# Latent-attention layer followed by a capacity-limited top-8 mixture of experts

A Trainium2 kernel in raw Bass, and a series of changes to it. Each change is traced through the code, then its result is given.

The kernel normalises the rows, builds keys, values and router choices, and then forms queries, attention and expert products with hand-placed semaphores between five engine streams. Queries are made in 64 steps, 16 for each of four batches, with step `g` using PSUM bank `m % 4`, buffer `QR[m % 4]` and scratch `RT[m % 2]`. PE's `project` fills the bank, DVE's `rotate` and ACT's `nope` read it, Pool's `rope` adds the two rotary products, and PE's `q_t` transposes the result into banks 4 to 7. ACT's `q_high` and DVE's `q_low` then split the transposed queries into two half-precision parts. The counts `s_proj`, `s_ropa`, `s_nope`, `s_rope`, `s_qt`, `s_qhi` and `s_qlo` each rise by one per step and order the engines.

## The inputs

The reference program's inputs, by name, type and shape:

~~~text
L0_attn_h: float32 [4, 512, 256]
L0_attn_w_q_a: float32 [256, 192]
L0_attn_g_q_a: float32 [192]
L0_attn_w_q_b: float32 [192, 3072]
L0_attn_w_kv_a: float32 [256, 128]
L0_attn_g_kv_a: float32 [64]
L0_attn_w_kv_b: float32 [64, 4096]
L0_attn_w_o: float32 [2048, 256]
L0_ffn_router_w: float32 [64, 256]
L0_ffn_w_gate: float32 [64, 256, 96]
L0_ffn_w_up: float32 [64, 256, 96]
L0_ffn_w_down: float32 [64, 96, 256]
~~~

## The kernel

This version passes the check below. Parts that the changes do not touch are left out, as marked.

~~~python
from contextlib import ExitStack
import concourse.bass as bass
from concourse import mybir
ALU = mybir.AluOpType
ACT = mybir.ActivationFunctionType
AX = mybir.AxisListType
F32 = mybir.dt.float32
F16 = mybir.dt.float16
BF16 = mybir.dt.bfloat16
U32 = mybir.dt.uint32
P = 128
B, S, H = 4, 512, 256
T = B * S
NH, NOPE, ROPE, VD = 16, 128, 64, 128
RQ, RK = 192, 64
E, TOPK, F, CAP = 64, 8, 96, 64
NB = T // P
QB = S // P
HP = NH // 2
NC = H // P
SCALE = float((NOPE + ROPE) ** -0.5)
LN_EPS, RMS_EPS = 1e-5, 1e-6
W_KV, W_RT, W_W = RQ, RQ + RK + ROPE, RQ + RK + ROPE + E
A_DUP, A_KV, A_PE, A_RT, A_W = RQ, RQ + 64, RQ + 64 + RK, RQ + 64 + RK + ROPE, RQ + 64 + RK + ROPE + E
R_WT, R_W = H, H + E
MROWS = T + CAP
C_COS, C_SIN, C_ID, C_KEY, C_OFF, C_SLOT, C_MASK, C_W = 0, 256, 512, 640, 656, 658, 659, 787
IORDER = [3, 2, 1, 0]
UNITS = B * QB
PAIRS = E // 2
ROUNDS = 9
# ... lines 32 to 49 left out
def mla_moe_kernel(nc, h, w_q_a, g_q_a, w_q_b, w_kv_a, g_kv_a, w_kv_b, w_o, router_w, w_gate, w_up,
# ... lines 51 to 53 left out
    rows_d = nc.dram_tensor("token_rows", [T + CAP, R_W], F32, kind="Internal").ap()
    first_d = nc.dram_tensor("first_tokens", [E, CAP], F32, kind="Internal").ap()
    moe_d = nc.dram_tensor("moe_sums", [2 * MROWS, H], F32, kind="Internal").ap()
    with ExitStack() as ctx:
        def sb(name, shape, dt):
            return ctx.enter_context(nc.sbuf_tensor(name, shape, dt))
        def sem(name):
            return ctx.enter_context(nc.semaphore(name))
        qreg = sb("queries", [P, B * HP * 2 * 2 * S], F16)
        Q = qreg[:, :].rearrange("p (b h s l q) -> p b h s l q", b=B, h=HP, s=2, l=2)
        KT = sb("keys_t", [P, 2, T], F16)
        V = sb("values", [P, NB, RK], F32)
        WVO = sb("w_values_out", [P, 2, HP, H], F16)
# ... lines 67 to 70 left out
        KM = sb("first_of_halves", [P, 8 * ROUNDS + CAP], F32)
        EIGHT = sb("eight_keys", [P, 8], F32)
        K64 = sb("first_of_all", [E, CAP], F32)
        KX = sb("first_by_slot", [P, PAIRS], F32)
        ROWNO = sb("slot_rows", [P, PAIRS], F32)
        EMPTY = sb("slot_empty", [P, PAIRS], F32)
# ... lines 77 to 79 left out
        def room(n):
            a = early[:, at[0]:at[0] + n]
            at[0] += n
            return a
# ... lines 84 to 87 left out
        WKV = room(NH * 256).rearrange("p (h n) -> p h n", h=NH)
        WO = room(NH * H).rearrange("p (h n) -> p h n", h=NH)
        AL = room(NB * A_W).rearrange("p (j n) -> p j n", n=A_W)
        wa_at = at[0]
        WA = room(NC * W_W).rearrange("p (c n) -> p c n", c=NC)
# ... lines 93 to 107 left out
        WT = [KT[:, n, :].bitcast(F32)[:, 0:320] for n in range(2)]
        LR, SEL, EX = (x_sb.rearrange("p j n -> p (j n)")[:, i * NB * E:(i + 1) * NB * E]
                            .rearrange("p (j e) -> p j e", e=E) for i in range(3))
        SELK = LR.rearrange("p (j a) e -> p j a e", a=2)
        assert wa_at + NC * W_W + H >= wa_at + T // 2 and wa_at >= 3 * HP * 2 * S
        KEYT = early[:, wa_at:wa_at + T // 2]
        ROPA, ROPB = (xnT[:, 0, i * NB * E:(i + 1) * NB * E].rearrange("p (j e) -> p j e", e=E) for i in range(2))
        KR = xnT[:, 1, :].rearrange("p (j n) -> p j n", n=P)
# ... lines 116 to 118 left out
        WCOL = [wcol[:, n:n + 1] for n in range(2)]
        idx = sb("indices", [P, 8], U32)
        at[0] = 0
        def lot(n):
            a = work[:, at[0]:at[0] + n]
            at[0] += n
            return a
        WC0 = lot(2 * NH * P // 2).bitcast(F16).rearrange("p (l n) -> p l n", l=2)
        WC1 = lot(NH * P // 2).bitcast(F16)
        QA = lot(4 * T // 2).bitcast(F16).rearrange("p (k t) -> p k t", k=4)
        QR = [lot(512).rearrange("p (h n) -> p h n", h=4) for _ in range(2)]
        RT = [lot(256).rearrange("p (h n) -> p h n", h=4) for _ in range(2)]
        rows_at = at[0]
        ROWS = lot(NB * R_W).rearrange("p (j n) -> p j n", n=R_W)
        at[0] = 0
        PR = [lot(2 * S).rearrange("p (s k) -> p s k", s=2) for _ in range(4)]
        PT = [lot(2 * S).rearrange("p (s k) -> p s k", s=2) for _ in range(2)]
        XB = [xb0[:, :], lot(R_W)]
        Y = [lot(H) for _ in range(2)]
        XBT = lot(H).rearrange("p (c n) -> p c n", c=NC)
        EG, D1, RG, GR, HM = (lot(F) for _ in range(5))
        HMT = lot(P)
        assert at[0] <= rows_at
        at[0] = rows_at
        QR += [work[:, rows_at + 3840 + 512 * n:rows_at + 4352 + 512 * n].rearrange("p (h n) -> p h n", h=4)
               for n in range(2)]
        WGU = []
        WD = []
        for _ in range(4):
            WGU.append(lot(2 * 2 * NC * F).rearrange("p (e g n) -> p e g n", e=2, g=2))
            WD.append(lot(2 * H).rearrange("p (e n) -> p e n", e=2))
        at[0] = 0
        MA, MB, XR, OUT = ([lot(H) for _ in range(4)] for _ in range(4))
        nmax = small[:, 0:8].rearrange("p (g s) -> p g s", s=2)
        sums = small[:, 8:16].rearrange("p (g s) -> p g s", s=2)
        rinv = small[:, 16:24].rearrange("p (g s) -> p g s", s=2)
        bank = ctx.enter_context(nc.psum_tensor("psum", [P, 8, 512], F32))
        s_cst, s_wa, s_g, s_whead, s_wo = (sem(n) for n in ("s_cst", "s_wa", "s_g", "s_whead", "s_wo"))
        s_x = [sem(f"s_x{g}") for g in range(QB)]
        s_zrow, s_rowsd, s_moe0 = sem("s_zrow"), sem("s_rowsd"), sem("s_moe0")
        s_dv, s_dvr = sem("s_dve_step"), sem("s_dve_route")
        s_var, s_sd, s_xn, s_xt, s_xte = (sem(n) for n in ("s_var", "s_sd", "s_xn", "s_xt", "s_xte"))
        s_rt, s_rte, s_a, s_al, s_ssq = (sem(n) for n in ("s_rt", "s_rte", "s_a", "s_al", "s_ssq"))
        s_kss, s_rv, s_rsd, s_rr, s_qan = (sem(n) for n in ("s_kss", "s_rv", "s_rsd", "s_rr", "s_qan"))
        s_cb, s_wt, s_wte, s_cmb, s_vo = (sem(n) for n in ("s_cb", "s_wt", "s_wte", "s_cmb", "s_vo"))
        s_hic, s_loc, s_hivo, s_lovo, s_pehi, s_pelo = (
            sem(n) for n in ("s_hic", "s_loc", "s_hivo", "s_lovo", "s_pehi", "s_pelo"))
        s_warm = sem("s_warm")
        s_ropk, s_den, s_rowsw = sem("s_ropk"), sem("s_den"), sem("s_rowsw")
        s_v, s_kr, s_kt, s_khi, s_klo = (sem(n) for n in ("s_v", "s_kr", "s_kt", "s_khi", "s_klo"))
        s_qa, s_qahi, s_qalo = sem("s_qa"), sem("s_qahi"), sem("s_qalo")
        s_sub, s_ex, s_sel, s_selk, s_selt, s_key = (
            sem(n) for n in ("s_sub", "s_ex", "s_sel", "s_selk", "s_selt", "s_key"))
        s_tk, s_first, s_firstd, s_kx, s_no = (sem(n) for n in ("s_tk", "s_first", "s_firstd", "s_kx", "s_no"))
        s_proj, s_ropa, s_rope, s_nope, s_qt, s_qhi, s_qlo = (
            sem(n) for n in ("s_proj", "s_ropa", "s_rope", "s_nope", "s_qt", "s_qhi", "s_qlo"))
        s_sc, s_max, s_exp, s_rin = (sem(n) for n in ("s_sc", "s_max", "s_exp", "s_rin"))
        s_nrm = [sem(f"s_nrm{s}") for s in range(2)]
        s_pt = [sem(f"s_pt{s}") for s in range(2)]
        s_pte = [sem(f"s_pte{s}") for s in range(2)]
        s_pv, s_ohi, s_olo = sem("s_pv"), sem("s_ohi"), sem("s_olo")
        s_w = [sem(f"s_w{q}") for q in range(4)]
        s_xb = [sem(f"s_xb{q}") for q in range(2)]
        s_wc = [sem(f"s_wc{q}") for q in range(2)]
        s_f, s_xbt, s_eg, s_hd, s_hm, s_hmt, s_y, s_add = (
            sem(n) for n in ("s_f", "s_xbt", "s_eg", "s_hd", "s_hm", "s_hmt", "s_y", "s_add"))
        s_base, s_bl, s_fin, s_o = sem("s_base"), [sem(f"s_bl{n}") for n in range(4)], sem("s_fin"), sem("s_o")
        s_out = [sem(f"s_out{n}") for n in range(4)]
        block = ctx.enter_context(nc.Block())
        def unit(u):
            return u // QB, IORDER[u % QB]
        def heads(a, n=NH):
            return a.rearrange("p (h n) -> p h n", h=n)
        def after(eng, semaphore, value):
            if not isinstance(value, int) or value > 0:
                eng.wait_ge(semaphore, value)
        def one(i):
            return bass.ds(i, 1)
        @block.sync
        def _(sp):
            sp.dma_start(cst[:, :], consts[:, 0:C_MASK]).then_inc(s_cst, 16)
            sp.dma_start(late_c, consts[:, C_MASK:C_W]).then_inc(s_cst, 16)
            for g in range(QB):
                sp.dma_start(x_sb[:, 4 * g:4 * g + 4, :], x_d[:, 4 * g:4 * g + 4, :]).then_inc(s_x[g], 16)
            sp.dma_start(WQ0.rearrange("p h n -> p (h n)"), w_q_b[0:P, :]).then_inc(s_whead, 16)
            sp.dma_start(WQ1.rearrange("p h n -> p (h n)")[0:RQ - P, :], w_q_b[P:RQ, :]).then_inc(s_whead, 16)
            sp.dma_start(WKV.rearrange("p h n -> p (h n)")[0:RK, :], w_kv_b).then_inc(s_whead, 16)
            sp.dma_start(WO, w_o.rearrange("(h v) n -> v h n", v=VD)).then_inc(s_wo, 16)
            sp.wait_ge(s_zrow, 1)
            sp.dma_start(rows_d[T:T + CAP, :], zrow[0:CAP, :]).then_inc(s_rowsd, 16)
            sp.dma_start(moe_d.rearrange("(a p) n -> p a n", p=P),
                         zrow[:, 0:H].unsqueeze(1).broadcast_to([P, 2 * MROWS // P, H])).then_inc(s_moe0, 16)
            rows_v = rows_d[0:T, :].rearrange("(j p) n -> p j n", p=P)
            sp.wait_ge(s_xn, QB)
            sp.dma_start(rows_v[:, :, 0:H], ROWS[:, :, 0:H]).then_inc(s_rowsd, 16)
            sp.wait_ge(s_rowsw, 1)
            sp.dma_start(rows_v[:, :, R_WT:R_W], ROWS[:, :, R_WT:R_W]).then_inc(s_rowsd, 16)
            def slot_weights(k, n, p):
                sp.wait_ge(s_xb[k], n * 16)
                for e in range(2):
                    r = slice(e * CAP, (e + 1) * CAP)
                    sp.dma_start(WCOL[k][r, :], XB[k][r, bass.ds(p * 2 + (R_WT + e), 1)],
                                 allow_slow_non_contiguous=True).then_inc(s_wc[k], 16)
            def load_weights(q, p):
                for g, w in enumerate((w_gate, w_up)):
                    sp.dma_start(WGU[q][:, :, g, :],
                                 w[bass.ds(p * 2, 2), :, :].rearrange("e (p c) f -> p e (c f)", c=NC))\
                        .then_inc(s_w[q], 16)
                sp.dma_start(WD[q][0:F, :, :], w_down[bass.ds(p * 2, 2), :, :].rearrange("e f n -> f e n"))\
                    .then_inc(s_w[q], 16)
# ... lines 229 to 237 left out
            slot_weights(0, 1, 0)
            sp.wait_ge(s_qt, 4 * NB)
            load_weights(3, 3)
            slot_weights(1, 1, 1)
            def refill(hp, last):
                for q in range(4):
                    p = hp * 4 + q
                    if not last or q < 2:
                        sp.wait_ge(s_y, p + 1)
                        slot_weights(q % 2, hp * 2 + q // 2 + 2, p + 2)
                    if not last:
                        sp.wait_ge(s_f, p * 4 + 4)
                        load_weights(q, p + 4)
# ... lines 251 to 257 left out
            def load_base(n, j):
                sp.dma_start(XR[n], x_d[:, one(j), :].rearrange("p a n -> p (a n)")).then_inc(s_bl[n], 16)
                for dst, a in ((MA, 0), (MB, 1)):
                    sp.dma_start(dst[n], moe_v[a][:, one(j), :].rearrange("p a n -> p (a n)")).then_inc(s_bl[n], 16)
            def store(n, j):
                sp.wait_ge(s_o, j + 1)
                sp.dma_start(out_d[:, one(j), :].rearrange("p a n -> p (a n)"), OUT[n]).then_inc(s_out[n], 16)
# ... lines 265 to 275 left out
        def _(pool):
# ... lines 277 to 281 left out
            pool.wait_ge(s_al, NB)
            pool.tensor_tensor(ROPA.rearrange("p (b i) n -> p b i n", i=QB), kpe, cosk, ALU.mult).then_inc(s_ropk, 1)
            for n in range(2):
                o = 32 * n
                pool.tensor_tensor(ROPB.rearrange("p (b i) n -> p b i n", i=QB)[:, :, :, o:o + 32],
                                   kpe[:, :, :, 32 - o:64 - o], sink[:, :, :, o:o + 32], ALU.mult).then_inc(s_ropk, 1)
            pool.wait_ge(s_ropk, 3)
            pool.tensor_tensor(KR[:, :, RK:P], ROPA, ROPB, ALU.add).then_inc(s_kr, 1)
            pool.wait_ge(s_rr, 1)
            for j in range(NB):
                pool.tensor_scalar(AL[:, j, 0:A_KV], AL[:, j, 0:A_KV], rr[:, 0, j:j + 1], 1.0, ALU.mult,
                                   ALU.mult).then_inc(s_qan, 1)
            pool.wait_ge(s_sel, 1)
            for n in range(2):
                a = slice(8 * n, 8 * n + 8)
                pool.tensor_tensor(SELK[:, :, n, :], SEL[:, a, :], cst[:, C_KEY + 8 * n:C_KEY + 8 * n + 8].unsqueeze(2)
                                   .broadcast_to([P, 8, E]), ALU.mult).then_inc(s_selk, 1)
            pool.wait_ge(s_den, 1)
            pool.tensor_tensor(ROWS[:, :, R_WT:R_W], EX, den[:, 0, :].unsqueeze(2).broadcast_to([P, NB, E]),
                               ALU.mult).then_inc(s_rowsw, 1)
            def meet(cell):
                pool.tensor_tensor(small[0:1, 32 + cell:33 + cell], cst[0:1, 0:1], cst[0:1, 0:1], ALU.add)
            def fetch(q, p):
                pool.wait_ge(s_no, p + 1)
                after(pool, s_y, p - 1)
                meet(8 + q)
                pool.indirect_dma_start(XB[q % 2], None, rows_d,
                                        bass.IndirectOffsetOnAxis(idx[:, 2 * q:2 * q + 1], 0),
                                        bounds_check=T + CAP - 1).then_inc(s_xb[q % 2], 16)
            def norm(g, u):
                _, i = unit(u % UNITS)
                nk = (i + 1) * P
                pool.wait_ge(s_rin, g + 1)
                meet(u % 4)
                for s in range(2):
                    t = PR[u % 4][:, s, 0:nk]
                    pool.tensor_scalar(t, t, rinv[:, u % 4, s:s + 1], 1.0, ALU.mult, ALU.mult).then_inc(s_nrm[s], 1)
            def add_rows(q, p):
                pool.wait_ge(s_y, p + 1)
                after(pool, s_add, p * 16)
                meet(4 + q)
                pool.indirect_dma_start(moe_d, bass.IndirectOffsetOnAxis(idx[:, 2 * q + 1:2 * q + 2], 0), Y[q % 2], None,
                                        bounds_check=2 * MROWS - 1, compute_op=ALU.add).then_inc(s_add, 16)
            def rope(g, m):
                pool.wait_ge(s_ropa, g + 1)
                qr = QR[m % 4][:, :, 64:P]
                pool.tensor_tensor(qr, qr, RT[m % 2], ALU.add).then_inc(s_rope, 1)
            with pool.Fori(0, B) as b:
                for m in range(16):
                    rope(b * 16 + m, m)
            pool.wait_ge(s_rowsd, 48)
            fetch(0, 0)
            pool.wait_ge(s_qt, 4 * NB)
            fetch(1, 1)
            pool.wait_ge(s_moe0, 16)
            for u in range(2):
                norm(u, u)
            def step(hp, last):
                for u in range(UNITS):
                    g = hp * UNITS + u
                    q = u // 4
                    if not last or u + 2 < UNITS:
                        norm(g + 2, u + 2)
                    if u % 4 == 0 and not (last and q == 3) and not (isinstance(hp, int) and hp == 0 and q == 0):
                        fetch((q + 1) % 4, hp * 4 + q + 1)
                    if u % 4 == 3:
                        add_rows(u // 4, hp * 4 + u // 4)
# ... lines 349 to 352 left out
            def base(n, b):
                pool.wait_ge(s_bl[n], b * 48 + 48)
                pool.tensor_tensor(XR[n], XR[n], MA[n], ALU.add).then_inc(s_base, 1)
                pool.wait_ge(s_base, (b * 4 + n) * 2 + 1)
                pool.tensor_tensor(XR[n], XR[n], MB[n], ALU.add).then_inc(s_base, 1)
# ... lines 358 to 361 left out
        def _(act):
# ... lines 363 to 367 left out
            act.activation(small[:, 40:41], small[:, 40:41], ACT.Sqrt)
            act.dma_start(gq[:, 0:1], g_q_a[0:P].unsqueeze(1)).then_inc(s_g, 16)
            act.dma_start(gq[0:RQ - P, 1:2], g_q_a[P:RQ].unsqueeze(1)).then_inc(s_g, 16)
            act.dma_start(gkv, g_kv_a.unsqueeze(0).broadcast_to([P, RK])).then_inc(s_g, 16)
            for g in range(QB):
                act.wait_ge(s_var, g + 1)
# ... lines 374 to 378 left out
            def xt_out(g):
                for c in range(NC):
                    act.wait_ge(s_xt, g * NC + c + 1)
                    act.activation(xnT[:, c, g * S:(g + 1) * S], bank[:, c, :], ACT.Copy).then_inc(s_xte, 1)
            def first_out(j):
                act.wait_ge(s_a, j + 1)
                act.activation(AL[:, j, 0:RQ], bank[:, 2 + j % 2, 0:RQ], ACT.Copy)
                act.activation(AL[:, j, A_DUP:A_W], bank[:, 2 + j % 2, P:W_W], ACT.Copy).then_inc(s_al, 1)
                act.wait_ge(s_al, j + 1)
                if j >= 1:
                    act.wait_ge(s_ssq, j)
                act.activation(sq_junk, AL[:, j, 0:RQ], ACT.Square, accum_out=ssq[:, 0, j:j + 1]).then_inc(s_ssq, 1)
# ... lines 391 to 399 left out
            for hd in range(NH + 1):
                if hd < NH:
                    act.wait_ge(s_wt, hd + 1)
                    if hd >= 2:
                        act.wait_ge(s_vo, hd - 1)
                    act.activation(WT[hd % 2], bank[:, 4 + hd % 2, 0:320], ACT.Copy).then_inc(s_wte, 1)
                if hd >= 2 and hd % 2 == 0:
                    act.wait_ge(s_vo, hd)
                    n = hd // 2 - 1
                    act.activation(WVO[:, 0, n, :], bank[:, (2 + n) % 4, 0:H], ACT.Copy).then_inc(s_hivo, 1)
                if hd == 4:
                    act.wait_ge(s_whead, 48)
                    act.activation(heads(WC0[:, 0, :])[:, :, 64:P], WQ0[:, :, NOPE:RQ], ACT.Copy,
                                   scale=gs[:, 0:1]).then_inc(s_pehi, 1)
                    act.activation(heads(WC1)[0:64, :, 64:P], WQ1[0:64, :, NOPE:RQ], ACT.Copy,
                                   scale=gs[0:64, 1:2]).then_inc(s_pehi, 1)
                if hd == 7:
                    act.wait_ge(s_sub, 1)
                    act.activation(EX, EX, ACT.Exp).then_inc(s_ex, 1)
                if hd >= 8 and hd % 8 == 0:
                    n = hd // 8 - 1
                    act.wait_ge(s_cmb, n + 1)
                    act.activation(heads(WC0[:, 0, :])[:, 8 * n:8 * n + 8, 0:64], heads(bank[:, 6, :], 8), ACT.Copy,
                                   scale=gs[:, 0:1]).then_inc(s_hic, 1)
                    act.activation(heads(WC1)[0:64, 8 * n:8 * n + 8, 0:64], heads(bank[0:64, 7, :], 8), ACT.Copy,
                                   scale=gs[0:64, 1:2]).then_inc(s_hic, 1)
            act.wait_ge(s_v, 1)
            act.activation(KR[:, :, 0:RK], V[:, :, :], ACT.Copy).then_inc(s_kr, 1)
            for g in range(QB):
                act.wait_ge(s_kt, g + 1)
                act.activation(KT[:, 0, g * S:(g + 1) * S], bank[:, g, :], ACT.Copy).then_inc(s_khi, 1)
            for g in range(QB):
                for c in range(2):
                    n = 2 * g + c
                    act.wait_ge(s_qa, n + 1)
                    act.activation(QA[:, 2 * c, g * S:(g + 1) * S], bank[:, n % 4, :], ACT.Copy).then_inc(s_qahi, 1)
            act.wait_ge(s_selt, 1)
            act.activation(KEYT, bank[:, 4:6, :].rearrange("p a n -> p (a n)"), ACT.Copy).then_inc(s_key, 1)
            def nope(g, m):
                act.wait_ge(s_ropa, g + 1)
                act.activation(QR[m % 4][:, :, 0:64], bank[:, m % 4, :].rearrange("p (h n) -> p h n", h=4)[:, :, 0:64],
                               ACT.Copy).then_inc(s_nope, 1)
            def q_high(g, b, m):
                act.wait_ge(s_qt, g + 1)
                n, cols = m % 4, slice((m // 4) * P, (m // 4 + 1) * P)
                act.activation(Q[:, one(b), 2 * n:2 * n + 2, :, 0, cols].rearrange("p a h s q -> p (a h s) q"),
                               bank[:, 4 + n, :].rearrange("p (h q) -> p h q", h=4), ACT.Copy).then_inc(s_qhi, 1)
            def queries(b, last):
                for m in range(16):
                    g = b * 16 + m
                    if not last or m + 1 < 16:
                        nope(g + 1, m + 1)
                    q_high(g, b, m)
            act.wait_ge(s_moe0, 16)
            act.wait_ge(s_rowsw, 1)
            nope(0, 0)
            queries(0, False)
            with act.Fori(1, B - 1) as b:
                queries(b, False)
            act.wait_ge(s_tk, 3 * ROUNDS)
            queries(B - 1, True)
            def exps(g, u):
                _, i = unit(u % UNITS)
                nk = (i + 1) * P
                act.wait_ge(s_max, g + 1)
                for s in range(2):
                    ins = act.activation(PR[u % 4][:, s, 0:nk], bank[:, 2 * (u % 2) + s, 0:nk], ACT.Exp,
                                         bias=nmax[:, u % 4, s:s + 1], accum_out=sums[:, u % 4, s:s + 1])
                ins.then_inc(s_exp, 1)
            def pt_out(g, u):
                _, i = unit(u % UNITS)
                nk = (i + 1) * P
                act.wait_ge(s_pt[1], g + 1)
                act.activation(PT[u % 2][:, 1, 0:nk], bank[:, 5, 0:nk], ACT.Copy).then_inc(s_pte[1], 1)
            def o_high(g, hp, u):
                b, i = unit(u)
                act.wait_ge(s_pv, g + 1)
                act.activation(Q[:, b, one(hp), 0, 0, i * P:(i + 1) * P].rearrange("p a q -> p (a q)"),
                               bank[:, 6, 0:P], ACT.Copy).then_inc(s_ohi, 1)
            def experts(g, hp, u):
                q, f = u // 4, u % 4
                p = hp * 4 + q
                if f == 0:
                    act.wait_ge(s_f, g + 1)
                    act.activation(XBT.rearrange("p c n -> p (c n)"), bank[:, 7, 0:H], ACT.Copy).then_inc(s_xbt, 1)
                if f == 1:
                    act.wait_ge(s_f, g + 1)
                    act.activation(EG, bank[:, 7, 0:F], ACT.Exp, scale=-1.0).then_inc(s_eg, 1)
                if f == 2:
                    act.wait_ge(s_f, g + 1)
                    act.activation(HMT[0:F, :], bank[0:F, 7, 0:P], ACT.Copy).then_inc(s_hmt, 1)
            act.wait_ge(s_qt, 4 * NB)
            for u in range(2):
                exps(u, u)
            pt_out(0, 0)
            def attend(hp, last):
                for u in range(UNITS):
                    g = hp * UNITS + u
# ... lines 498 to 510 left out
        def _(dve):
            step = [0]
            def link(ins):
                step[0] += 1
                ins.then_inc(s_dv, 1)
                dve.wait_ge(s_dv, step[0])
            dve.wait_ge(s_cst, 32)
            dve.tensor_copy(identb[:, :], ident).then_inc(s_cb, 1)
            dve.tensor_copy(maskb[:, :], late_c[:, 0:P]).then_inc(s_cb, 1)
            def statistics(g):
                dve.wait_ge(s_x[g], 16)
# ... lines 522 to 529 left out
            def rsqrt(y, root, v, t):
                link(dve.reciprocal(y, root))
                link(dve.tensor_tensor(t, y, y, ALU.mult))
                link(dve.tensor_tensor(t, t, v, ALU.mult))
                link(dve.tensor_scalar(t, t, -0.5, 1.5, ALU.mult, ALU.add))
                return dve.tensor_tensor(y, y, t, ALU.mult)
            def normalise(g):
                dve.wait_ge(s_sd, g + 1)
                a = slice(4 * g, 4 * g + 4)
                link(rsqrt(rs[:, a], sd[:, a], ve[:, a], nt[:, a]))
                for j in range(4 * g, 4 * g + 4):
                    ins = dve.tensor_scalar(ROWS[:, j, 0:H], x_sb[:, j, :], mv[:, j, 0:1], rs[:, j:j + 1],
                                            ALU.subtract, ALU.mult)
                ins.then_inc(s_xn, 1)
# ... lines 544 to 548 left out
            dve.wait_ge(s_g, 48)
            dve.tensor_scalar(gs[:, 0:1], gq[:, 0:1], SCALE, None, ALU.mult).then_inc(s_cb, 1)
            dve.tensor_scalar(gs[0:64, 1:2], gq[0:64, 1:2], SCALE, None, ALU.mult).then_inc(s_cb, 1)
            for j in range(NB):
                dve.wait_ge(s_al, j + 1)
# ... lines 554 to 558 left out
            dve.wait_ge(s_ssq, NB)
            dve.tensor_scalar(rv[:, 0, :], ssq[:, 0, :], 1.0 / RQ, RMS_EPS, ALU.mult, ALU.add).then_inc(s_rv, 1)
            dve.tensor_scalar(rv[:, 1, :], ssq[:, 1, :], 1.0 / RK, RMS_EPS, ALU.mult, ALU.add).then_inc(s_rv, 1)
            for j in range(NB):
                ins = dve.match_replace(LR[:, j, :], M8[:, j, :], AL[:, j, A_RT:A_W], -3e38)
# ... lines 564 to 572 left out
            dve.tensor_tensor(SEL, LR, logits, ALU.not_equal).then_inc(s_sel, 1)
            dve.tensor_tensor(EX, logits, M8[:, :, 0:1].broadcast_to([P, NB, E]), ALU.subtract).then_inc(s_sub, 1)
            def low_scaled(dst, src, scale, high):
                return dve.scalar_tensor_tensor(out=dst, in0=src, scalar=scale, in1=high, op0=ALU.mult,
                                                op1=ALU.subtract)
            def values_out_low(n):
                dve.wait_ge(s_hivo, n + 1)
                dve.tensor_tensor(WVO[:, 1, n, :], bank[:, (2 + n) % 4, 0:H], WVO[:, 0, n, :], ALU.subtract)\
                    .then_inc(s_lovo, 1)
            def combined_low(m):
                a = slice(8 * m, 8 * m + 8)
                dve.wait_ge(s_hic, 2 * m + 2)
                low_scaled(heads(WC0[:, 1, :])[:, a, 0:64], heads(bank[:, 6, :], 8), gs[:, 0:1],
                           heads(WC0[:, 0, :])[:, a, 0:64]).then_inc(s_loc, 1)
                low_scaled(heads(WC1)[64:P, a, 0:64], heads(bank[0:64, 7, :], 8), gs[0:64, 1:2],
                           heads(WC1)[0:64, a, 0:64]).then_inc(s_loc, 1)
# ... lines 589 to 599 left out
            link(dve.tensor_reduce(den[:, 0, :], EX, AX.X, ALU.add))
            link(dve.tensor_tensor(EX, EX, SEL, ALU.mult))
            values_out_low(5)
            link(dve.tensor_reduce(den[:, 1, :], EX, AX.X, ALU.add))
            link(dve.scalar_tensor_tensor(out=den[:, 2, :], in0=den[:, 0, :], scalar=1e-20, in1=den[:, 1, :],
                                          op0=ALU.mult, op1=ALU.add))
            dve.reciprocal(den[:, 0, :], den[:, 2, :]).then_inc(s_den, 1)
            values_out_low(6)
            values_out_low(7)
            combined_low(1)
            for g in range(QB):
                dve.wait_ge(s_khi, g + 1)
                cols = slice(g * S, (g + 1) * S)
                dve.tensor_tensor(KT[:, 1, cols], bank[:, g, :], KT[:, 0, cols], ALU.subtract).then_inc(s_klo, 1)
            for g in range(QB):
                for c in range(2):
                    n = 2 * g + c
                    dve.wait_ge(s_qahi, n + 1)
                    cols = slice(g * S, (g + 1) * S)
                    dve.tensor_tensor(QA[:, 2 * c + 1, cols], bank[:, n % 4, :], QA[:, 2 * c, cols],
                                      ALU.subtract).then_inc(s_qalo, 1)
            def rotate(g, m):
                i = (m // 4) % QB
                pe = heads(bank[:, m % 4, :], 4)[:, :, 64:P]
                qr, tmp = QR[m % 4], RT[m % 2]
                cos, sin = (cst[:, c + i * 64:c + (i + 1) * 64].unsqueeze(1).broadcast_to([P, 4, ROPE])
                            for c in (C_COS, C_SIN))
                halves = "p h (a n) -> p h a n"
                dve.wait_ge(s_proj, g + 1)
                after(dve, s_qt, g - 3)
                after(dve, s_rope, g - 1)
                dve.tensor_tensor(qr[:, :, 64:P], pe, cos, ALU.mult)
                dve.tensor_tensor(tmp.rearrange(halves, a=2), pe.rearrange(halves, a=2)[:, :, ::-1, :],
                                  sin.rearrange(halves, a=2), ALU.mult).then_inc(s_ropa, 1)
            def q_low(g, b, m):
                dve.wait_ge(s_qhi, g + 1)
                n, cols = m % 4, slice((m // 4) * P, (m // 4 + 1) * P)
                q = [Q[:, one(b), 2 * n:2 * n + 2, :, l, cols].rearrange("p a h s q -> p (a h s) q") for l in range(2)]
                dve.tensor_tensor(q[1], heads(bank[:, 4 + n, :], 4), q[0], ALU.subtract).then_inc(s_qlo, 1)
            def first_of_halves(n, half):
                after(dve, s_tk, 3 * n + half)
                dve.tensor_copy(small[0:1, 48 + half:49 + half], cst[0:1, 0:1])
                if half == 0:
                    dve.max(EIGHT[:, :], KEYT).then_inc(s_tk, 1)
                else:
                    dve.match_replace(KEYT, EIGHT[:, :], KEYT, 0.0).then_inc(s_tk, 1)
                    dve.tensor_copy(KM[:, bass.ds(n * 8, 8)], EIGHT[:, :]).then_inc(s_tk, 1)
            def first_of_all(n):
                if n == 0:
                    dve.wait_ge(s_tk, 3 * ROUNDS)
                    dve.tensor_copy(KM[0:E, 8 * ROUNDS:], KM[E:P, 0:CAP]).then_inc(s_tk, 1)
                dve.wait_ge(s_tk, 3 * ROUNDS + 1 + n)
                dve.max(K64[:, 8 * n:8 * n + 8], KM[0:E, :]).then_inc(s_first, 1)
                if n < 7:
                    dve.wait_ge(s_first, n + 1)
                    dve.match_replace(KM[0:E, :], K64[:, 8 * n:8 * n + 8], KM[0:E, :], 0.0).then_inc(s_tk, 1)
            def row_numbers():
                dve.wait_ge(s_kx, 32)
                dve.tensor_scalar(EMPTY[:, :], KX[:, :], 0.0, cst[:, C_SLOT:C_SLOT + 1], ALU.is_equal, ALU.mult)
                link(dve.tensor_scalar(ROWNO[:, :], KX[:, :], -1.0, float(T), ALU.mult, ALU.add))
                link(dve.tensor_tensor(ROWNO[:, :], ROWNO[:, :], EMPTY[:, :], ALU.add))
            def indices(q, p):
                after(dve, s_add, (p - 3) * 16)
                dve.tensor_tensor(idx[:, 2 * q:2 * q + 2], ROWNO[:, one(p)].broadcast_to([P, 2]),
                                  cst[:, C_OFF:C_OFF + 2], ALU.add).then_inc(s_no, 1)
            def queries(b, last):
                for m in range(16):
                    g = b * 16 + m
                    if not last or m + 1 < 16:
                        rotate(g + 1, m + 1)
                    if m > 0:
                        q_low(g - 1, b, m - 1)
                    if not last and m % 5 in (1, 3):
                        first_of_halves(b * 3 + m // 5, m % 5 // 2)
                    if last and m < 8:
                        first_of_all(m)
                    if last and m == 14:
                        row_numbers()
                        for q in range(2):
                            indices(q, q)
                q_low(b * 16 + 15, b, 15)
# ... lines 681 to 687 left out
            def row_max(g, u):
                _, i = unit(u % UNITS)
                dve.wait_ge(s_sc, g + 1)
                x = 2 * (u % 2)
                dve.tensor_reduce(nmax[:, u % 4, :], bank[:, x:x + 2, 0:(i + 1) * P], AX.X, ALU.max, negate=True)\
                    .then_inc(s_max, 1)
            def recip(g, u):
                dve.wait_ge(s_exp, g + 1)
                dve.reciprocal(rinv[:, u % 4, :], sums[:, u % 4, :]).then_inc(s_rin, 1)
            def pt_out(g, u):
                _, i = unit(u % UNITS)
                nk = (i + 1) * P
                dve.wait_ge(s_pt[0], g + 1)
                dve.tensor_copy(PT[u % 2][:, 0, 0:nk], bank[:, 4, 0:nk]).then_inc(s_pte[0], 1)
            def o_low(g, hp, u):
                b, i = unit(u)
                dve.wait_ge(s_ohi, g + 1)
                o = [Q[:, b, one(hp), 0, l, i * P:(i + 1) * P].rearrange("p a q -> p (a q)") for l in range(2)]
                dve.tensor_tensor(o[1], bank[:, 6, 0:P], o[0], ALU.subtract).then_inc(s_olo, 1)
            def experts(g, hp, u, last):
                q, f = u // 4, u % 4
                p = hp * 4 + q
# ... lines 710 to 713 left out
                if f == 1:
# ... lines 715 to 718 left out
                    dve.wait_ge(s_hd, p * 3 + 2)
                    dve.tensor_tensor(GR, bank[:, 7, 0:F], RG, ALU.mult).then_inc(s_hd, 1)
                    dve.wait_ge(s_hd, p * 3 + 3)
                    dve.tensor_tensor(HM, bank[:, 7, F:2 * F], GR, ALU.mult).then_inc(s_hm, 1)
                if f == 3:
                    dve.wait_ge(s_f, g + 1)
                    dve.wait_ge(s_wc[q % 2], (hp * 2 + q // 2) * 32 + 32)
                    dve.tensor_scalar(Y[q % 2], bank[:, 7, 0:H], WCOL[q % 2], None, ALU.mult).then_inc(s_y, 1)
            for u in range(3):
                row_max(u, u)
                if u < 2:
                    recip(u, u)
            pt_out(0, 0)
            def attend(hp, last):
                for u in range(UNITS):
                    g = hp * UNITS + u
# ... lines 735 to 748 left out
            def finish(b, n):
                j = b * 4 + n
                dve.wait_ge(s_fin, j + 1)
                dve.wait_ge(s_base, j * 2 + 2)
                after(dve, s_out[n], b * 16)
                dve.tensor_tensor(OUT[n], bank[:, n, 0:H], XR[n], ALU.add).then_inc(s_o, 1)
# ... lines 755 to 760 left out
        def _(pe):
            pe.wait_ge(s_cst, 32)
            pe.wait_ge(s_wa, 48)
            for c in range(NC):
                ins = pe.transpose(bank[:, 2, c * E:(c + 1) * E], rt_row[0:E, c * P:(c + 1) * P], ident[0:E, 0:E])
            ins.then_inc(s_rt, 1)
            def x_t(g):
                pe.wait_ge(s_xn, g + 1)
                for c in range(NC):
                    if g >= 1:
                        pe.wait_ge(s_xte, (g - 1) * NC + c + 1)
                    for n in range(4):
                        ins = pe.transpose(bank[:, c, n * P:(n + 1) * P], ROWS[:, 4 * g + n, c * P:(c + 1) * P], ident)
                    ins.then_inc(s_xt, 1)
            def first(j):
                pe.wait_ge(s_xte, (j // 4 + 1) * NC)
                if j >= 2:
                    pe.wait_ge(s_al, j - 1)
                for c in range(NC):
                    ins = pe.matmul(bank[:, 2 + j % 2, 0:W_W], xnT[:, c, j * P:(j + 1) * P], WA[:, c, :],
                                    start=(c == 0), stop=(c == NC - 1))
                ins.then_inc(s_a, 1)
# ... lines 783 to 791 left out
            def head_t(hd):
                if hd >= 2:
                    pe.wait_ge(s_wte, hd - 1)
                o = bank[:, 4 + hd % 2, :]
                pe.transpose(o[:, 0:P], WQ0[:, hd, 0:NOPE], ident)
                pe.transpose(o[:, P:RQ], WQ1[0:64, hd, 0:NOPE], ident[0:64, 0:64])
                pe.transpose(o[:, RQ:256], WKV[0:64, hd, 0:NOPE], ident[0:64, 0:64])
                pe.transpose(o[:, 256:320], WKV[0:64, hd, NOPE:256], ident[0:64, 0:64]).then_inc(s_wt, 1)
# ... lines 800 to 827 left out
            for g in range(QB):
                for c in range(2):
                    m = 2 * g + c
                    if m < 4:
                        pe.wait_ge(s_klo, m + 1)
                    else:
                        pe.wait_ge(s_qalo, m - 3)
                    for n in range(4):
                        a0 = 0 if c == 0 else P
                        ins = pe.transpose(bank[:, m % 4, n * P:(n + 1) * P], AL[:, 4 * g + n, a0:a0 + P], ident)
                    ins.then_inc(s_qa, 1)
# ... lines 839 to 843 left out
            ins.then_inc(s_selt, 1)
            def project(g, b, m):
                j = b * 4 + m // 4
                n = m % 4
                after(pe, s_nope, g - 3)
                w = [WC0[:, 0, n * S:(n + 1) * S], WC0[:, 1, n * S:(n + 1) * S], WC1[:, n * S:(n + 1) * S]]
                for k, (a, c) in enumerate(((0, 0), (0, 1), (1, 0), (2, 2), (3, 2))):
                    x = QA[:, a, bass.ds(j * P, P)]
                    ins = pe.matmul(bank[:, n, :], x, w[c], start=(k == 0), stop=(k == 4))
                ins.then_inc(s_proj, 1)
            def q_t(g, m):
                pe.wait_ge(s_rope, g + 1)
                pe.wait_ge(s_nope, g + 1)
                after(pe, s_qlo, g - 3)
                for k in range(4):
                    ins = pe.transpose(bank[:, 4 + m % 4, k * P:(k + 1) * P], QR[m % 4][:, k, :], ident)
                ins.then_inc(s_qt, 1)
            def queries(b, last):
                for m in range(16):
                    g = b * 16 + m
                    if not last or m + 2 < 16:
                        project(g + 2, b if m + 2 < 16 else b + 1, (m + 2) % 16)
                    q_t(g, m)
            pe.wait_ge(s_klo, QB)
            pe.wait_ge(s_qalo, 2 * QB)
            pe.wait_ge(s_loc, 4)
            pe.wait_ge(s_pelo, 2)
            project(0, 0, 0)
            project(1, 0, 1)
            queries(0, False)
            with pe.Fori(1, B - 1) as b:
                queries(b, False)
            queries(B - 1, True)
            def scores(g, hp, u):
                b, i = unit(u)
                nk = (i + 1) * P
                after(pe, s_exp, g - 1)
                for s in range(2):
                    o = bank[:, 2 * (u % 2) + s, :]
                    q = [Q[:, b, one(hp), s, l, i * P:nk].rearrange("p a q -> p (a q)") for l in range(2)]
                    k = [KT[:, l, b * S:b * S + nk] for l in range(2)]
                    pe.matmul(o[:, 0:nk], q[0], k[0], start=True, stop=False)
# ... lines 886 to 889 left out
            def probs_t(g, u):
                _, i = unit(u)
                for s in range(2):
                    pe.wait_ge(s_nrm[s], g + 1)
                    after(pe, s_pte[s], g)
                    for k in range(i + 1):
                        ins = pe.transpose(bank[:, 4 + s, k * P:(k + 1) * P], PR[u % 4][:, s, k * P:(k + 1) * P], ident)
                    ins.then_inc(s_pt[s], 1)
# ... lines 898 to 934 left out
            pe.wait_ge(s_cb, 2)
            pe.wait_ge(s_nope, 4 * NB)
            pe.wait_ge(s_qlo, 4 * NB)
            for u in range(3):
                scores(u, 0, u)
            probs_t(0, 0)
            def attend(hp, last):
                for u in range(UNITS):
                    g = hp * UNITS + u
# ... lines 944 to 953 left out
            def project_out(b, n):
                after(pe, s_o, b * 4 + n - 3)
                for hp in range(HP):
                    o = [Q[:, one(b), hp, 0, l, n * P:(n + 1) * P].rearrange("p a q -> p (a q)") for l in range(2)]
                    for k, (x, w) in enumerate(((0, 0), (0, 1), (1, 0))):
                        ins = pe.matmul(bank[:, n, 0:H], o[x], WVO[:, w, hp, :], start=(hp == 0 and k == 0),
                                        stop=(hp == HP - 1 and k == 2))
                ins.then_inc(s_fin, 1)
# ... lines 962 to 968 left out
_INS = ['L0_attn_h', 'L0_attn_w_q_a', 'L0_attn_g_q_a', 'L0_attn_w_q_b', 'L0_attn_w_kv_a', 'L0_attn_g_kv_a',
        'L0_attn_w_kv_b', 'L0_attn_w_o', 'L0_ffn_router_w', 'L0_ffn_w_gate', 'L0_ffn_w_up', 'L0_ffn_w_down']
_OUTS = [((B, S, H), 'float32')]
def kernel(**inputs):
# ... lines 973 to 978 left out
    for name in _INS:
        a = _np.ascontiguousarray(inputs[name])
        arrays[f"in_{name}_dram"] = a
        args.append(nc.dram_tensor(f"in_{name}_dram", a.shape, _mybir.dt.from_np(a.dtype), kind="ExternalInput").ap())
    arrays["constants_dram"] = table()
    args.append(nc.dram_tensor("constants_dram", (P, C_W), F32, kind="ExternalInput").ap())
    for i, (shape, dtype) in enumerate(_OUTS):
        dt = _mybir.dt.from_np(_np.dtype(dtype))
        args.append(nc.dram_tensor(f"out_{i}_dram", shape, dt, kind="ExternalOutput").ap())
# ... lines 988 to 992 left out
~~~

## The check

Each version is built for the chip and then run in the instruction-level simulator with its race detector on. The run must end, and the outputs must be finite and agree with the reference within bounds. A version can fail by a data race (a PSUM bank conflict among them), a semaphore race, a deadlock, NaN or inf, wrong values, a read of memory that it has not written, or a refusal by the build. The simulator fills memory that was never written with NaN and refuses most reads of bytes that still belong to an earlier tile.

## Change 1, to the kernel above

~~~diff
--- before.py
+++ after.py
@@ -853,7 +853,6 @@
                 ins.then_inc(s_proj, 1)
             def q_t(g, m):
                 pe.wait_ge(s_rope, g + 1)
-                pe.wait_ge(s_nope, g + 1)
                 after(pe, s_qlo, g - 3)
                 for k in range(4):
                     ins = pe.transpose(bank[:, 4 + m % 4, k * P:(k + 1) * P], QR[m % 4][:, k, :], ident)
~~~

The change removes `pe.wait_ge(s_nope, g + 1)` from `q_t`, so the transposes there wait only on `s_rope` and `s_qlo`. Two things are to be checked: whether `nope`'s write of columns 0:64 of `QR[m % 4]` is complete before `q_t` reads them, and whether `project` writes `bank[:, n, :]` only after `nope` and `rotate` have read that bank's previous contents.

`nope(g, m)` on ACT waits with `act.wait_ge(s_ropa, g + 1)`, copies columns 0:64 of each head into `QR[m % 4]` and adds one to `s_nope`. Pool's `rope(g, m)` waits for the same `s_ropa` value, adds `RT[m % 2]` into columns 64:P and adds one to `s_rope`. Neither waits for the other, so `s_rope` at `g + 1` vouches for columns 64:P only.

At step 0, `after(pe, s_qlo, g - 3)` emits no wait. The preceding `project` of step 2 has an `s_nope` target of -1 and emits none either. PE can therefore transpose `QR[0][:, k, :]`, all 128 columns of a head, while ACT is still writing 0:64.

The banks stay guarded: `project` keeps `after(pe, s_nope, g - 3)`, step `g` reuses the bank of step `g - 4`, and `nope` of that step runs behind its `rotate`. The read of `QR[0]` in `q_t(0, 0)` races with the write in `nope(0, 0)`.

Verdict: it fails with a data race.

Result: the version failed with a data race.

~~~text
RaceCondition: Single-core race (core 0)
READ(work) without proper synchronization with prior op WRITE(work) which is Activation instruction #115, but this READ is only synchronized with Activation instructions through #113.
Prior Instruction I-1200 : ACT Activation wait:S[s_ropa]>=1 out=[dt.float32@work_set+7168:[[13824, 128], [128, 4], [1, 64]]] in=[dt.float32@psum_set:[[4096, 128], [128, 4], [1, 64]], 0, 1, 0] func=ActivationFunctionType.Copy  update:S[s_nope]++1
Current Instruction I-4348 :  PE Matmult wait:S[s_rope]>=1 out=[dt.float32@psum_set+2048:[[4096, 128], [1, 128]]] in=[dt.float32@constants_set+512:[[659, 128], [1, 128]], dt.float32@work_set+7168:[[13824, 128], [1, 128]]] start_tensor_calc=True stop_tensor_calc=True is_transpose=True tile_size=(128, 128) tile_position=(0, 0) 
~~~

## Change 2, to the kernel above

~~~diff
--- before.py
+++ after.py
@@ -170,8 +170,8 @@
         s_sub, s_ex, s_sel, s_selk, s_selt, s_key = (
             sem(n) for n in ("s_sub", "s_ex", "s_sel", "s_selk", "s_selt", "s_key"))
         s_tk, s_first, s_firstd, s_kx, s_no = (sem(n) for n in ("s_tk", "s_first", "s_firstd", "s_kx", "s_no"))
-        s_proj, s_ropa, s_rope, s_nope, s_qt, s_qhi, s_qlo = (
-            sem(n) for n in ("s_proj", "s_ropa", "s_rope", "s_nope", "s_qt", "s_qhi", "s_qlo"))
+        s_proj, s_ropa, s_cos, s_rope, s_nope, s_qt, s_qhi, s_qlo = (
+            sem(n) for n in ("s_proj", "s_ropa", "s_cos", "s_rope", "s_nope", "s_qt", "s_qhi", "s_qlo"))
         s_sc, s_max, s_exp, s_rin = (sem(n) for n in ("s_sc", "s_max", "s_exp", "s_rin"))
         s_nrm = [sem(f"s_nrm{s}") for s in range(2)]
         s_pt = [sem(f"s_pt{s}") for s in range(2)]
@@ -323,8 +323,12 @@
                 pool.indirect_dma_start(moe_d, bass.IndirectOffsetOnAxis(idx[:, 2 * q + 1:2 * q + 2], 0), Y[q % 2], None,
                                         bounds_check=2 * MROWS - 1, compute_op=ALU.add).then_inc(s_add, 16)
             def rope(g, m):
-                pool.wait_ge(s_ropa, g + 1)
+                i = (m // 4) % QB
                 qr = QR[m % 4][:, :, 64:P]
+                pool.wait_ge(s_nope, g + 1)
+                cos = cst[:, C_COS + i * 64:C_COS + (i + 1) * 64].unsqueeze(1).broadcast_to([P, 4, ROPE])
+                pool.tensor_tensor(qr, qr, cos, ALU.mult).then_inc(s_cos, 1)
+                pool.wait_ge(s_cos, g + 1)
                 pool.tensor_tensor(qr, qr, RT[m % 2], ALU.add).then_inc(s_rope, 1)
             with pool.Fori(0, B) as b:
                 for m in range(16):
@@ -435,10 +439,10 @@
                     act.activation(QA[:, 2 * c, g * S:(g + 1) * S], bank[:, n % 4, :], ACT.Copy).then_inc(s_qahi, 1)
             act.wait_ge(s_selt, 1)
             act.activation(KEYT, bank[:, 4:6, :].rearrange("p a n -> p (a n)"), ACT.Copy).then_inc(s_key, 1)
-            def nope(g, m):
+            def four_heads(g, m):
                 act.wait_ge(s_ropa, g + 1)
-                act.activation(QR[m % 4][:, :, 0:64], bank[:, m % 4, :].rearrange("p (h n) -> p h n", h=4)[:, :, 0:64],
-                               ACT.Copy).then_inc(s_nope, 1)
+                after(act, s_qt, g - 3)
+                act.activation(QR[m % 4].rearrange("p h n -> p (h n)"), bank[:, m % 4, :], ACT.Copy).then_inc(s_nope, 1)
             def q_high(g, b, m):
                 act.wait_ge(s_qt, g + 1)
                 n, cols = m % 4, slice((m // 4) * P, (m // 4 + 1) * P)
@@ -448,11 +452,11 @@
                 for m in range(16):
                     g = b * 16 + m
                     if not last or m + 1 < 16:
-                        nope(g + 1, m + 1)
+                        four_heads(g + 1, m + 1)
                     q_high(g, b, m)
             act.wait_ge(s_moe0, 16)
             act.wait_ge(s_rowsw, 1)
-            nope(0, 0)
+            four_heads(0, 0)
             queries(0, False)
             with act.Fori(1, B - 1) as b:
                 queries(b, False)
@@ -621,15 +625,11 @@
             def rotate(g, m):
                 i = (m // 4) % QB
                 pe = heads(bank[:, m % 4, :], 4)[:, :, 64:P]
-                qr, tmp = QR[m % 4], RT[m % 2]
-                cos, sin = (cst[:, c + i * 64:c + (i + 1) * 64].unsqueeze(1).broadcast_to([P, 4, ROPE])
-                            for c in (C_COS, C_SIN))
+                sin = cst[:, C_SIN + i * 64:C_SIN + (i + 1) * 64].unsqueeze(1).broadcast_to([P, 4, ROPE])
                 halves = "p h (a n) -> p h a n"
                 dve.wait_ge(s_proj, g + 1)
-                after(dve, s_qt, g - 3)
                 after(dve, s_rope, g - 1)
-                dve.tensor_tensor(qr[:, :, 64:P], pe, cos, ALU.mult)
-                dve.tensor_tensor(tmp.rearrange(halves, a=2), pe.rearrange(halves, a=2)[:, :, ::-1, :],
+                dve.tensor_tensor(RT[m % 2].rearrange(halves, a=2), pe.rearrange(halves, a=2)[:, :, ::-1, :],
                                   sin.rearrange(halves, a=2), ALU.mult).then_inc(s_ropa, 1)
             def q_low(g, b, m):
                 dve.wait_ge(s_qhi, g + 1)
@@ -853,7 +853,6 @@
                 ins.then_inc(s_proj, 1)
             def q_t(g, m):
                 pe.wait_ge(s_rope, g + 1)
-                pe.wait_ge(s_nope, g + 1)
                 after(pe, s_qlo, g - 3)
                 for k in range(4):
                     ins = pe.transpose(bank[:, 4 + m % 4, k * P:(k + 1) * P], QR[m % 4][:, k, :], ident)
@@ -861,8 +860,8 @@
             def queries(b, last):
                 for m in range(16):
                     g = b * 16 + m
-                    if not last or m + 2 < 16:
-                        project(g + 2, b if m + 2 < 16 else b + 1, (m + 2) % 16)
+                    if not last or m + 3 < 16:
+                        project(g + 3, b if m + 3 < 16 else b + 1, (m + 3) % 16)
                     q_t(g, m)
             pe.wait_ge(s_klo, QB)
             pe.wait_ge(s_qalo, 2 * QB)
@@ -870,6 +869,7 @@
             pe.wait_ge(s_pelo, 2)
             project(0, 0, 0)
             project(1, 0, 1)
+            project(2, 0, 2)
             queries(0, False)
             with pe.Fori(1, B - 1) as b:
                 queries(b, False)
~~~

The change has ACT copy all of `QR[m % 4]` from PSUM, moves the cosine multiply to Pool, drops `q_t`'s `s_nope` wait, and runs `project` three steps ahead. Two things are to be checked: whether `s_rope` reaching `g + 1` implies that every column of `QR[m % 4]` is final, and whether `project` overwrites a bank only after `four_heads` and `rotate` have read it.

ACT's `four_heads(g, m)` writes all 512 columns of `QR[m % 4]` and then raises `s_nope`. Pool's `rope` waits for `s_nope` at `g + 1`, multiplies columns 64:P by the cosine, waits for `s_cos` at `g + 1`, adds `RT[m % 2]` and raises `s_rope`. `RT[m % 2]` is ready because ACT awaited `s_ropa` from `rotate` before copying. Thus `s_rope` at `g + 1` stands behind the copy, the multiply and the add, and every column is final for `q_t`. Reuse is guarded too: `four_heads` of step `g + 4` waits for `s_qt` at `g + 1`, and `rotate` of step `g + 2` for `s_rope` at `g + 1`.

Steps 0, 1 and 2 are projected before the loop, and the loop issues `g + 3` up to 63, each once. Step `g + 4` takes the bank of step `g` after `s_nope` reaches `g + 1`, which follows `four_heads` and, through `s_ropa`, `rotate`. `project(g + 3, ...)` needs `four_heads` of step `g - 1`, whose `s_qt` target `g - 4`, like the target `g - 2` of the `q_high` ahead of it on ACT, counts transposes already issued, so no circle forms.

Verdict: it passes the check.

Result: the version passed the check.

## Change 3, on top of change 2

~~~diff
--- before.py
+++ after.py
@@ -860,8 +860,8 @@
             def queries(b, last):
                 for m in range(16):
                     g = b * 16 + m
-                    if not last or m + 3 < 16:
-                        project(g + 3, b if m + 3 < 16 else b + 1, (m + 3) % 16)
+                    if not last or m + 2 < 16:
+                        project(g + 2, b if m + 2 < 16 else b + 1, (m + 2) % 16)
                     q_t(g, m)
             pe.wait_ge(s_klo, QB)
             pe.wait_ge(s_qalo, 2 * QB)
~~~

The change makes the loop in PE's `queries` call `project` for step `g + 2` instead of `g + 3`, and leaves the three calls before the loop as they are. Two things are to be checked: whether `s_proj` reaching `g + 1` means that the product of step `g` is complete, and whether each `project` writes its bank only after `four_heads` and `rotate` have finished reading it.

Before the loop PE calls `project(0, 0, 0)`, `project(1, 0, 1)` and `project(2, 0, 2)`, each adding one to `s_proj`. The first trip has `g` = 0 and `m` = 0, so `project(g + 2, ...)` issues step 2 again. `s_proj` reaches 3 with the first product of step 2 and 4 with the repeat. `rotate(2, 2)` waits for 3, which the first product satisfies; nothing in that count covers the repeat.

For the repeat, `after(pe, s_nope, g - 3)` has target -1 and emits no wait, so its five matmuls into `bank[:, 2, :]` follow directly. The other wait in `rotate(2, 2)`, `s_rope` at 1, depends on step 0 only. DVE can therefore read bank 2 for the sine product while PE is writing it, an overlap that the Trainium skill's page "PSUM — Partial Sum Buffer" says the hardware does not arbitrate.

The count also runs one ahead afterwards: `rotate(3, 3)` waits for 4, which the repeat supplies before step 3 is projected. DVE issues `rotate(2, 2)` before it, so bank 2 is the first conflict.

Verdict: it fails with a data race.

Result: the version failed with a data race.

~~~text
PsumBankConflict: PSUM bank conflict (core 0): DVE READ(psum) and the earlier PE WRITE(psum) both use PSUM bank 2, partitions 0-31, and nothing orders them: the earlier instruction is PE instruction #253 and engine DVE is only synchronized with PE instructions through #249. Two engines may not access one 2048-byte PSUM bank within the same 32-partition quadrant at the same time, reads included and whether or not their bytes overlap (here partitions 0-127 on PE and 0-127 on DVE): the bank is one single-ported RAM per partition and the hardware does not arbitrate. On trn2 the NEFF runs to completion and NRT reports TRAINIUM_NC_ERROR_TYPE_PSUM_COLLISION (NRT_EXEC_COMPLETED_WITH_ERR, code 1004), a colliding read can return corrupted data and a colliding Activation or DVE write is mostly dropped; measured for every pairing of a PE write, an Activation read or write and a DVE read or write in one block, clean across quadrants and across banks. Order the two with a semaphore wait, or put them on different banks. (neuron-cc's scheduler fences such pairs, in a pass concourse does not run; Tile serializes the accesses to each PSUM bank.)
[cut]
~~~

## Change 4, on top of change 2

~~~diff
--- before.py
+++ after.py
@@ -625,11 +625,15 @@
             def rotate(g, m):
                 i = (m // 4) % QB
                 pe = heads(bank[:, m % 4, :], 4)[:, :, 64:P]
-                sin = cst[:, C_SIN + i * 64:C_SIN + (i + 1) * 64].unsqueeze(1).broadcast_to([P, 4, ROPE])
+                qr, tmp = QR[m % 4], RT[m % 2]
+                cos, sin = (cst[:, c + i * 64:c + (i + 1) * 64].unsqueeze(1).broadcast_to([P, 4, ROPE])
+                            for c in (C_COS, C_SIN))
                 halves = "p h (a n) -> p h a n"
                 dve.wait_ge(s_proj, g + 1)
+                after(dve, s_qt, g - 3)
                 after(dve, s_rope, g - 1)
-                dve.tensor_tensor(RT[m % 2].rearrange(halves, a=2), pe.rearrange(halves, a=2)[:, :, ::-1, :],
+                dve.tensor_tensor(qr[:, :, 64:P], pe, cos, ALU.mult)
+                dve.tensor_tensor(tmp.rearrange(halves, a=2), pe.rearrange(halves, a=2)[:, :, ::-1, :],
                                   sin.rearrange(halves, a=2), ALU.mult).then_inc(s_ropa, 1)
             def q_low(g, b, m):
                 dve.wait_ge(s_qhi, g + 1)
@@ -853,6 +857,7 @@
                 ins.then_inc(s_proj, 1)
             def q_t(g, m):
                 pe.wait_ge(s_rope, g + 1)
+                pe.wait_ge(s_nope, g + 1)
                 after(pe, s_qlo, g - 3)
                 for k in range(4):
                     ins = pe.transpose(bank[:, 4 + m % 4, k * P:(k + 1) * P], QR[m % 4][:, k, :], ident)
@@ -860,8 +865,8 @@
             def queries(b, last):
                 for m in range(16):
                     g = b * 16 + m
-                    if not last or m + 3 < 16:
-                        project(g + 3, b if m + 3 < 16 else b + 1, (m + 3) % 16)
+                    if not last or m + 2 < 16:
+                        project(g + 2, b if m + 2 < 16 else b + 1, (m + 2) % 16)
                     q_t(g, m)
             pe.wait_ge(s_klo, QB)
             pe.wait_ge(s_qalo, 2 * QB)
~~~

The change restores `rotate`'s cosine product into `QR`, `q_t`'s wait on `s_nope`, and a lead of two for `project` in PE's `queries` loop. Two things are to be checked: whether `rotate`'s write to `QR[m % 4]` is ordered against `four_heads` so that the cosine applies once, and whether the `project` calls before and inside the loop issue each step exactly once for `s_proj`.

`rotate` writes `pe` times `cos` into columns 64:P of `QR[m % 4]`, and its second instruction raises `s_ropa`. VectorE's queue is strict FIFO by the Trainium skill's page "PSUM — Partial Sum Buffer". `four_heads` waits for `s_ropa` at `g + 1` and then overwrites all 512 columns from the bank. Pool multiplies by the cosine after `s_nope`. The DVE product is dead, and the cosine applies once; that place holds.

The three calls before the loop issue steps 0, 1 and 2, and the first trip, with `g` = 0, calls `project(g + 2, ...)`, so step 2 is issued twice. The repeat's `s_nope` target is -1, so its matmuls enter `bank[:, 2, :]` without a wait. `rotate(2, 2)` waits for `s_proj` at 3, which the first product supplies. Its `s_qt` target is -1, and `s_rope` at 1 reaches back to step 0 only.

The read of `pe` in `dve.tensor_tensor(qr[:, :, 64:P], pe, cos, ALU.mult)` is thus unordered against the repeat's writes to bank 2. The early count at step 3 is a later fault, since `rotate(3, 3)` follows on DVE.

Verdict: it fails with a data race.

Result: the version failed with a data race.

~~~text
PsumBankConflict: PSUM bank conflict (core 0): DVE READ(psum) and the earlier PE WRITE(psum) both use PSUM bank 2, partitions 0-31, and nothing orders them: the earlier instruction is PE instruction #254 and engine DVE is only synchronized with PE instructions through #249. Two engines may not access one 2048-byte PSUM bank within the same 32-partition quadrant at the same time, reads included and whether or not their bytes overlap (here partitions 0-127 on PE and 0-127 on DVE): the bank is one single-ported RAM per partition and the hardware does not arbitrate. On trn2 the NEFF runs to completion and NRT reports TRAINIUM_NC_ERROR_TYPE_PSUM_COLLISION (NRT_EXEC_COMPLETED_WITH_ERR, code 1004), a colliding read can return corrupted data and a colliding Activation or DVE write is mostly dropped; measured for every pairing of a PE write, an Activation read or write and a DVE read or write in one block, clean across quadrants and across banks. Order the two with a semaphore wait, or put them on different banks. (neuron-cc's scheduler fences such pairs, in a pass concourse does not run; Tile serializes the accesses to each PSUM bank.)
[cut]
~~~
